# A change to a kernel

A Trainium2 kernel in raw Bass. Each change is traced through the code before it is run; then its result is given, and at the end why.

## The inputs

From the reference program:

~~~python
kernel_name = 'mk_xattn_seq_d1_seqx_r2_9a43aa'
~~~

The reference program's inputs, by name, type and shape:

~~~text
x: float32 [8, 512, 1024]
ctx_2048: float32 [8, 512, 1024]
mask_Bx1xSxS2_ff0: float32 [8, 1, 512, 512]
L0_xattn_Wq: float32 [1024, 1024]
L0_xattn_bq: float32 [1024]
L0_xattn_Wk: float32 [1024, 256]
L0_xattn_bk: float32 [256]
L0_xattn_Wv: float32 [1024, 256]
L0_xattn_bv: float32 [256]
L0_xattn_Wo: float32 [1024, 1024]
L0_xattn_bo: float32 [1024]
L0_xattn_gamma: float32 [1024]
L0_xattn_beta: float32 [1024]
~~~

## The kernel

This version passes the check below. Parts that the changes do not touch are left out, as marked.

~~~python
from contextlib import ExitStack
import concourse.bass as bass
from concourse import mybir
F32 = mybir.dt.float32
F32R = mybir.dt.float32r
ALU = mybir.AluOpType
ACT = mybir.ActivationFunctionType
P = 128
# ... lines 9 to 23 stand in the diff
        at.append((pos, len(at), entry))
    more = not (last and g == 7)
    mixed = 32 - HEAD - TAIL
    inner = 16 - HEAD - TAIL
    p2_at = list(range(HEAD)) + [HEAD + (mixed * (n + 1)) // (inner + 1) - 1 for n in range(inner)] + \
        list(range(32 - TAIL, 32))
# ... lines 30 to 35 stand in the diff
            put(x, "p1", i)
# ... lines 37 to 64 stand in the diff
            x = first + gap * d
# ... lines 66 to 101 stand in the diff
def prologue():
    at = [("x_load", 0, 0), ("x_load", 0, 1)] + [("w_load", k) for k in range(8)]
    at.append(("biases",))
    for src in range(2):
        if src == 1:
            at += [("x_load", src, 0), ("x_load", src, 1)]
        for d in range(8):
            if src == 0:
                at += [("w_split", d), ("w_load", d + 8)]
            at.append(("x_turn", src, d))
            if d + 2 < 8:
                at.append(("x_load", src, d + 2))
            at += [("x_hi", src, d), ("x_lo", src, d)]
            if d > 0:
                at.append(("mm", 4 * src, 3 * d - 3, 3 * d))
        at.append(("mm", 4 * src, 21, 24))
        if src == 0:
            at.append(("load_mask",))
            for k in range(8, 24):
                at.append(("w_split", k))
                if k + 8 < 24:
                    at.append(("w_load", k + 8))
        at += [("keep", 4 * src, 0), ("split", 4 * src, 0)]
        if src == 1:
            at.append(("load_stack",))
        for m in (range(1, 4) if src == 0 else range(5, 12)):
            at.append(("mm", m, 0, 24))
            at += [("keep", m, 0), ("split", m, 0)]
            if m in (5, 6):
                at += [("mask_turn", m - 5), ("mask_out", m - 5)]
            if m >= 6:
# ... lines 133 to 139 stand in the diff
    KV = wk.shape[1]
    HD = 32
    NG = KV // HD
    GH = D // KV
    KD = D // P
    LT, ST = L // P, S // P
    SCALE = float(HD) ** -0.5
    EPS = 1e-6
    NB = B
    assert (L, S, GH * HD, NG, KD) == (512, 512, P, 8, 8)
# ... lines 150 to 173 stand in the diff
        def sem(name):
            return stack.enter_context(nc.semaphore(name))
        def dram(name, shape, dt):
            return nc.dram_tensor(name, shape, dt, kind="Internal").ap()
        q_hi_d = dram("q_hi_d", [NB * NG, P, L], F32)
        q_lo_d = dram("q_lo_d", [NB * NG, P, L], F32)
        k_hi_d = dram("k_hi_d", [NB * 2, P, S], F32)
        k_lo_d = dram("k_lo_d", [NB * 2, P, S], F32)
        o_d = dram("o_d", [NB * NG, P, L], F32)
        r_d = dram("r_d", [NB * NG, GH, L], F32)
# ... lines 184 to 186 left out
        xT_hi = sb("xT_hi", [P, KD, L], F32R)
        xT_lo = sb("xT_lo", [P, KD, L], F32R)
        x_raw = sb("x_raw", [P, 2, L], F32)
        ident = sb("ident", [P, P], F32)
# ... lines 191 to 196 left out
        shift = sb("shift", [P, 2 * 4 * GH], F32R)
        shift_rows = sb("shift_rows", [2 * 4 * GH, P], F32R)
        vT_sb = sb("vT_sb", [P, 2, S], F32)
        sums = vT_sb[:, :, :].rearrange("p a s -> p (a s)")
        assert NG * NB * GH * L // P == 2 * S
        EARLY = NG * (NB - 1) * GH * L // P
        with ExitStack() as first_part:
            def sb1(name, shape, dt):
                return sb(name, shape, dt, first_part)
            mask_l = sb1("mask_l", [P, LT, S], F32)
            mask_s = sb1("mask_s", [P, ST, L], F32)
            probs = sb1("probs", [P, 8, L], F32)
            q_stack = [sb1(f"q_stack{i}", [98, GH, L], F32R) for i in range(2)]
            k_stack = [sb1(f"k_stack{i}", [98, S], F32R) for i in range(2)]
            v_sb = sb1("v_sb", [P, ST, KV], F32)
            part = sb1("part", [P, L], F32)
            part_hi = sb1("part_hi", [P, L], F32R)
            acc = sb1("acc", [P, GH, L], F32)
# ... lines 215 to 225 left out
        std = sb("std", [P, 1], F32)
        rstd = sb("rstd", [P, 1], F32)
        bank = [stack.enter_context(nc.psum_tensor(f"bank{i}", [P, 512], F32)) for i in range(8)]
        S, O_ps, R_ps, C = bank[0:4], bank[4], bank[5], bank[6:8]
        Y = bank[0:4]
        consts_ready = sem("consts_ready")
        biases_in = sem("biases_in")
        bias_scaled = sem("bias_scaled")
        w_in = [sem(f"w_in{i}") for i in range(8)]
        w_hi_done, w_lo_done = sem("w_hi_done"), sem("w_lo_done")
# ... lines 236 to 242 stand in the diff
        mask_in = sem("mask_in")
        stack_in = sem("stack_in")
        p1_done, max_done = sem("p1_done"), sem("max_done")
        neg_hi, neg_lo = sem("neg_hi"), sem("neg_lo")
        shift_in = sem("shift_in")
        p2_done, masked, exp_done = sem("p2_done"), sem("masked"), sem("exp_done")
        pv_done = sem("pv_done")
        acc_done, sum_done = sem("acc_done"), sem("sum_done")
        o_out, r_out, out_stored = sem("o_out"), sem("r_out"), sem("out_stored")
        wo_in = [sem("wo_in0"), sem("wo_in1")]
        wo_hi_done, wo_lo_done = sem("wo_hi_done"), sem("wo_lo_done")
        r_in, r_done, ri_stored = sem("r_in"), sem("r_done"), sem("ri_stored")
        rows_in = sem("rows_in")
        o_in = [sem(f"o_in{i}") for i in range(4)]
        normed, on_hi, on_lo = sem("normed"), sem("on_hi"), sem("on_lo")
        res_in = [sem("res_in0"), sem("res_in1")]
        res_bo = sem("res_bo")
        y_full, y_added = sem("y_full"), sem("y_added")
        y_stat, y_mv, y_std, y_rstd, y_cen = (sem(n) for n in ("y_stat", "y_mv", "y_std", "y_rstd", "y_cen"))
# ... lines 262 to 268 stand in the diff
        def wait(eng, s, value):
            if not (isinstance(value, int) and value <= 0):
                eng.wait_ge(s, value)
        def counted_ahead(eng, *values):
            for v in values:
                if not isinstance(v, int):
                    eng.lower_val(v)
        def walk(eng, do):
            for e in FIRST:
                do(-1, NG - 1, e)
            for g in range(NG):
                for e in STEPS[g]:
                    do(0, g, e)
            with eng.Fori(1, NB - 1) as t:
                for g in range(NG):
                    for e in STEPS[g]:
                        do(t, g, e)
            for g in range(NG):
                for e in LAST[g]:
                    do(NB - 1, g, e)
        def group(t, g):
            return NG * t + g
        def first(t, g):
# ... lines 292 to 307 stand in the diff
        def rows_of(a, part):
            cut = NG * (NB - 1)
            r = (a[0:cut] if part == 0 else a[cut:NG * NB]).rearrange("g h l -> (g h l)")
            return r.rearrange("(p f) -> p f", p=P)
        def halves(odd):
            if odd:
                return w_hi[:, :, D:D + 512], w_lo[:, :, D:D + 512]
            return xT_hi[:, :, :], xT_lo[:, :, :]
        block = stack.enter_context(nc.Block())
        @block.sync
        def _(sp):
# ... lines 319 to 323 left out
            def do(t, g, e):
                kind = e[0]
                if kind == "w_load":
                    k = e[1]
                    wait(sp, w_lo_done, k - 7)
                    for cols, src in w_piece(W_ORDER[k]):
                        sp.dma_start(probs[:, k % 8, cols], src).then_inc(w_in[k % 8], 16)
                elif kind == "biases":
                    with nc.allow_non_contiguous_dma(reason="bias columns, once"):
                        sp.dma_start(bq_c[:, :], bq.rearrange("(g p) -> p g", p=P)).then_inc(biases_in, 16)
                        sp.dma_start(bkv_c[:, 0:2], bk.rearrange("(g p) -> p g", p=P)).then_inc(biases_in, 16)
# ... lines 335 to 342 stand in the diff
                elif kind == "load_mask":
                    wait(sp, max_done, 128 * (t + 1))
                    sp.dma_start(mask_l[:, :, :], mask[t + 1, 0].rearrange("(a p) s -> p a s", p=P))\
                      .then_inc(mask_in, 16)
                elif kind == "split" and e[1] not in (2, 3) and not made_before(t, e):
                    m, nt = e[1], t - e[2]
                    sp.wait_ge(part_lo_done, split_no(nt, m))
                    hi_dst, lo_dst = (k_hi_d, k_lo_d) if m < 2 else (q_hi_d, q_lo_d)
                    row = 2 * (nt + 1) + m if m < 2 else NG * (nt + 1) + m - 4
                    sp.dma_start(hi_dst[row], part_hi[:, :].bitcast(F32)).then_inc(qk_stored, 16)
                    sp.dma_start(lo_dst[row], part[:, :]).then_inc(qk_stored, 16)
                elif kind == "load_stack":
                    G = group(t, g) + 1
                    b = (g + 1) % 2
                    nt, ng = (t, g + 1) if g + 1 < NG else (t + 1, 0)
                    counts = 16 * (G - 1), 32 * split_no(nt - 1, 4 + ng)
                    counted_ahead(sp, *counts)
                    wait(sp, p2_done, counts[0])
                    wait(sp, qk_stored, counts[1])
                    q_hi, q_lo = (a[G].rearrange("(h d) l -> d h l", h=GH) for a in (q_hi_d, q_lo_d))
                    kr = 2 * nt + ng // 4
                    k0 = HD * (ng % 4)
                    k_hi, k_lo = (a[kr][k0:k0 + HD, :] for a in (k_hi_d, k_lo_d))
                    for i, (q, k) in enumerate(((q_hi, k_hi), (q_lo, k_hi), (q_hi, k_lo))):
                        sp.dma_start(k_stack[b][HD * i:HD * (i + 1), :].bitcast(F32), k).then_inc(stack_in, 16)
                        sp.dma_start(q_stack[b][HD * i:HD * (i + 1), :, :].bitcast(F32), q).then_inc(stack_in, 16)
# ... lines 369 to 375 stand in the diff
                elif kind == "out_before" and not first(t, g):
# ... lines 377 to 383 stand in the diff
                    sp.dma_start(x_raw[:, n % 2, :], wo[(n // 2) * P:(n // 2 + 1) * P,
                                                        (n % 2) * 512:(n % 2 + 1) * 512]).then_inc(wo_in[n % 2], 16)
                elif kind == "recip":
                    sp.wait_ge(out_stored, 32 * NG * (NB - 1))
                    sp.dma_start(sums[:, 0:EARLY], rows_of(r_d, 0)).then_inc(r_in, 16)
                    sp.wait_ge(r_done, 1)
                    sp.dma_start(rows_of(ri_d, 0), sums[:, 0:EARLY]).then_inc(ri_stored, 16)
            def store_o(G):
                sp.wait_ge(o_out, G + 1)
                sp.dma_start(o_d[G], out_sb[:, :]).then_inc(out_stored, 16)
            def store_r(G):
                sp.wait_ge(r_out, G + 1)
                sp.dma_start(r_d[G], out_sb[0:P:HD, :]).then_inc(out_stored, 16)
# ... lines 397 to 404 left out
            def load_o(b, g):
                n = NG * b + g
                wait(sp, on_lo, n - 3)
# ... lines 408 to 411 left out
            def load_res(b, lt):
                T = LT * b + lt
                wait(sp, y_added, 2 * (T - 1))
                sp.dma_start(x_res[:, lt % 2, :], x[b, lt * P:(lt + 1) * P, :]).then_inc(res_in[lt % 2], 16)
            def store(b, lt):
                T = LT * b + lt
# ... lines 418 to 430 left out
            def batch_rows(b, more, further):
                for lt in range(LT):
# ... lines 433 to 451 left out
        def _(pool):
            nc.gpsimd.memset(ident[:, :], 0.0).then_inc(consts_ready, 1)
            nc.gpsimd.memset(ones[:, :], 1.0).then_inc(consts_ready, 1)
            nc.gpsimd.memset(eps_c[:, :], EPS).then_inc(consts_ready, 1)
            for i in range(2):
                pool.wait_ge(consts_ready, 3 + i)
                nc.gpsimd.memset(k_stack[i][96:98, :].bitcast(F32), 1.0).then_inc(consts_ready, 1)
            pool.wait_ge(consts_ready, 5)
            nc.gpsimd.affine_select(out=ident[:, :], in_=ident[:, :], compare_op=ALU.not_equal, fill=1.0, base=0,
                                    pattern=[[-1, P]], channel_multiplier=1).then_inc(consts_ready, 1)
            def do(t, g, e):
                kind = e[0]
                if kind == "split" and e[1] not in (2, 3) and not made_before(t, e):
# ... lines 465 to 488 stand in the diff
                d_hi, _ = halves(odd)
                pool.wait_ge(on_hi, n + 1)
                nc.gpsimd.tensor_tensor(d_lo[:, g, :], o_raw[:, g % 4, :], d_hi[:, g, :].bitcast(F32),
                                        ALU.subtract).then_inc(on_lo, 1)
            def residual(b, lt):
                T = LT * b + lt
                pool.wait_ge(res_in[lt % 2], 16 * (2 * b + lt // 2 + 1))
                nc.gpsimd.tensor_tensor(x_res[:, lt % 2, :], x_res[:, lt % 2, :], bo_b[:, :], ALU.add)\
                  .then_inc(res_bo, 1)
# ... lines 498 to 500 left out
            def batch_rows(b, odd, more):
                for lt in range(LT):
# ... lines 503 to 512 left out
        def _(act):
            def do(t, g, e):
                kind = e[0]
                if kind == "w_split":
                    k = e[1]
                    n = W_ORDER[k]
                    act.wait_ge(w_in[k % 8], 32 + 16 * (k // 8))
                    d, c = w_place(n)
                    nc.scalar.activation(w_hi[:, d, c:c + 512], probs[:, k % 8, :], ACT.Copy).then_inc(w_hi_done, 1)
                elif kind == "biases":
                    act.wait_ge(biases_in, 48)
                    nc.scalar.mul(bq_s[:, :], bq_c[:, :], SCALE).then_inc(bias_scaled, 1)
# ... lines 525 to 536 stand in the diff
                    else:
                        wait(act, qk_stored, 32 * (split_no(nt, m) - 1))
                        scale, bias = (1.0, bkv_c[:, m:m + 1]) if m < 2 else (SCALE, bq_s[:, m - 4:m - 3])
# ... lines 540 to 573 stand in the diff
                    out_r(group(t, g) - 1)
                elif kind == "wo_hi_lo":
# ... lines 576 to 583 stand in the diff
                nc.scalar.activation(out_sb[:, :], O_ps[:, :], ACT.Copy).then_inc(o_out, 1)
            def out_r(G):
                act.wait_ge(sum_done, G + 1)
# ... lines 587 to 592 stand in the diff
                n = NG * b + g
                d_hi, _ = halves(odd)
                act.wait_ge(normed, n + 1)
                wait(act, y_full, 8 * (b - 1) if not (isinstance(b, int) and b == 0) else 0)
                nc.scalar.activation(d_hi[:, g, :], o_raw[:, g % 4, :], ACT.Copy).then_inc(on_hi, 1)
            def root(b, lt):
                T = LT * b + lt
                act.wait_ge(y_mv, T + 1)
                nc.scalar.activation(std[:, :], mean_var[:, 1:2], ACT.Sqrt, bias=eps_c[:, :]).then_inc(y_std, 1)
            for g in range(NG):
                hi(0, g, 0)
            def batch_rows(b, odd, more):
                for lt in range(LT):
# ... lines 606 to 616 left out
        @block.vector
        def _(dve):
            def do(t, g, e):
                kind = e[0]
                if kind == "w_split":
                    k = e[1]
                    dve.wait_ge(w_hi_done, k + 1)
                    d, c = w_place(W_ORDER[k])
                    nc.vector.tensor_tensor(w_lo[:, d, c:c + 512], probs[:, k % 8, :],
# ... lines 626 to 634 stand in the diff
                    h, lt = i // 4, i % 4
                    if i == 0:
                        dve.wait_ge(mask_in, 16 * (t + 2) if g == 7 else 16 * (t + 1))
                    counted_ahead(dve, n + 1)
                    dve.wait_ge(w_hi_done, 24)
                    dve.wait_ge(p1_done, n + 1)
                    nc.vector.tensor_tensor_reduce(out=S[e[2]][:, :], in0=S[e[2]][:, :], in1=mask_l[:, lt, :],
                                                   scale=1.0, scalar=LOWEST, op0=ALU.add, op1=ALU.max,
                                                   accum_out=row_max[:, i:i + 1]).then_inc(max_done, 1)
# ... lines 644 to 652 stand in the diff
                                                   in1=shift[:, 0:16].bitcast(F32), op0=ALU.mult, op1=ALU.subtract)\
                      .then_inc(neg_lo, 1)
                elif kind == "p2":
                    i = e[1]
# ... lines 657 to 663 stand in the diff
                elif kind == "recip":
                    dve.wait_ge(r_in, 16)
                    nc.vector.reciprocal(sums[:, 0:EARLY], sums[:, 0:EARLY]).then_inc(r_done, 1)
            walk(dve, do)
            dve.wait_ge(r_in, 32)
            nc.vector.reciprocal(sums[:, EARLY:], sums[:, EARLY:]).then_inc(r_done, 1)
            def norm(b, g):
                n = NG * b + g
                dve.wait_ge(o_in[g % 4], 80 * (2 * b + g // 4 + 1))
# ... lines 673 to 676 left out
            def rows(b, lt):
                T = LT * b + lt
                i = lt % 2
                dve.wait_ge(res_bo, T + 1)
                for c in range(2):
                    dve.wait_ge(y_full, 2 * T + c + 1)
                    nc.vector.tensor_tensor(y_sb[:, i, c * 512:(c + 1) * 512], Y[2 * i + c][:, :],
                                            x_res[:, i, c * 512:(c + 1) * 512], ALU.add).then_inc(y_added, 1)
# ... lines 685 to 691 left out
                wait(dve, z_stored[i], 16 * (2 * b + lt // 2))
                nc.vector.scalar_tensor_tensor(out=z_sb[:, i, :], in0=y_sb[:, i, :], scalar=mean_var[:, 0:1],
                                               in1=gamma_b[:, :], op0=ALU.subtract, op1=ALU.mult).then_inc(y_cen, 1)
# ... lines 695 to 698 left out
                nc.vector.scalar_tensor_tensor(out=z_sb[:, i, :], in0=z_sb[:, i, :], scalar=rstd[:, :],
                                               in1=beta_b[:, :], op0=ALU.mult, op1=ALU.add).then_inc(z_done, 1)
            def batch_rows(b, more):
                for lt in range(LT):
# ... lines 703 to 705 left out
                    rows(b, lt)
            batch_rows(0, True)
            with dve.Fori(1, NB - 1) as b:
                batch_rows(b, True)
            batch_rows(NB - 1, False)
        @block.tensor
        def _(pe):
            pe.wait_ge(consts_ready, 6)
            def do(t, g, e):
# ... lines 715 to 727 stand in the diff
                    col = D + m * P if m < 4 else (m - 4) * P
# ... lines 729 to 739 stand in the diff
                        xx = (xT_hi, xT_lo, xT_hi)[part]
                        mm = nc.tensor.matmul(C[c][:, :], w[:, d, col:col + P], xx[:, d, :],
                                              start=(n == 0), stop=(n == 23))
                    if b == 24:
# ... lines 744 to 778 stand in the diff
                    i = e[1]
                    b = g % 2
# ... lines 781 to 787 stand in the diff
                    pv(t, group(t, g), g, e[1])
                elif kind == "sums_before" and not first(t, g):
# ... lines 790 to 812 stand in the diff
                mm.then_inc(pv_done, 1)
            def sums_over_keys(t, G, g):
# ... lines 815 to 821 stand in the diff
                mm.then_inc(sum_done, 1)
            walk(pe, do)
            pv(NB - 1, NB * NG - 1, NG - 1, 3)
            sums_over_keys(NB, NB * NG - 1, NG - 1)
            pe.wait_ge(wo_lo_done, 16)
            def batch_rows(b, odd):
                d_hi, d_lo = halves(odd)
                pe.wait_ge(on_lo, NG * (b + 1))
                for lt in range(LT):
                    T = LT * b + lt
                    i = lt % 2
                    for c in range(2):
                        if isinstance(b, int) and b == 0 and lt < 2:
                            pe.wait_ge(exp_done, 16 * NG * NB)
                            pe.wait_ge(max_done, 16 * NG * NB)
                        else:
                            pe.wait_ge(y_added, 2 * (T - 2) + c + 1)
                        for k in range(KD):
                            for n, (o, w) in enumerate(((d_hi, w_lo), (d_lo, w_hi), (d_hi, w_hi))):
                                mm = nc.tensor.matmul(Y[2 * i + c][:, :], o[:, k, lt * P:(lt + 1) * P],
                                                      w[:, k, c * 512:(c + 1) * 512],
                                                      start=(k == 0 and n == 0), stop=(k == KD - 1 and n == 2))
                        mm.then_inc(y_full, 1)
# ... lines 845 to 851 left out
def kernel(**inputs):
# ... lines 853 to 858 left out
    for name in _INS:
        a = _np.ascontiguousarray(inputs[name])
        arrays[f"in_{name}_dram"] = a
        args.append(nc.dram_tensor(f"in_{name}_dram", a.shape, _mybir.dt.from_np(a.dtype), kind="ExternalInput").ap())
    shape = inputs["x"].shape
    args.append(nc.dram_tensor("out_0_dram", shape, _mybir.dt.float32, kind="ExternalOutput").ap())
# ... lines 865 to 867 left out
~~~

## The check

Each version is built for the chip and then run in the instruction-level simulator with its race detector on. The run must end, and the outputs must be finite and agree with the reference within bounds. A version can fail by a data race, a semaphore race, a deadlock, NaN or inf, wrong values, a read of memory that it has not written, or a refusal by the build. The simulator fills memory that was never written with NaN and refuses most reads of bytes that still belong to an earlier tile.

## Change 1, to the kernel above

~~~diff
--- before.py
+++ after.py
@@ -9,15 +9,17 @@
 LOWEST = -3.4028234e38
 HEAD, TAIL = 5, 7
 FILL = 8
+EXP_LAG = 1.5
+SHIFT = (0.6, 1.6)
 PROJECT = {1: range(24, 60), 2: range(60, 96), 4: range(120, 162), 5: range(162, 204),
            6: range(204, 246), 7: range(246, 288)}
 def places(count):
-    return [2.2 + 29.3 * n / (count - FILL) for n in range(count - FILL)] + [31.8] * FILL
+    return [1.2 + 30.3 * n / (count - FILL) for n in range(count - FILL)] + [31.8] * FILL
 def finished(g):
-    if g in PROJECT:
-        at = places(len(PROJECT[g]))
-        return [(n // 24, at[n - PROJECT[g][0]]) for n in PROJECT[g] if n % 24 == 23]
-    return []
+    if g in (0, 3):
+        return [(4 * (g // 3), 31.8)]
+    at = places(len(PROJECT[g]))
+    return [(n // 24, at[n - PROJECT[g][0]]) for n in PROJECT[g] if n % 24 == 23]
 def timeline(g, project, last):
     at = []
     def put(pos, *entry):
@@ -30,6 +32,11 @@
     p1_at = [pos for pos in range(32) if pos not in p2_at]
     for i, x in enumerate(p2_at):
         put(x, "p2", i)
+        if x + EXP_LAG < 32:
+            put(x + EXP_LAG, "exp", i, 0)
+    for i, x in enumerate(p2_at):
+        if x + EXP_LAG >= 32:
+            put(x + EXP_LAG - 32, "exp", i, 1)
     if more:
         put(-0.5, "load_stack")
         for i, x in enumerate(p1_at):
@@ -37,28 +44,28 @@
         put(p1_at[-1] + 0.4, "shift_neg")
         put(p2_at[-TAIL] + SHIFT[0], "shift_turn")
         put(p2_at[-TAIL] + SHIFT[1], "shift_out")
-    put(p2_at[1] + 0.1, "pv_before")
-    put(p2_at[2] + 0.1, "out_before")
-    put(p2_at[3] + 0.1, "sums_before")
-    put(p2_at[3] + 3.1, "sums_out_before")
     for st in range(3):
-        put(p2_at[4 * st + 5] + 0.1, "pv", st)
+        put(PV[st], "pv", st)
+    put(PV[3], "pv_before")
+    put(PV[3] + 0.4, "out_before")
+    put(SUMS[0], "sums_before")
+    put(SUMS[1], "sums_out_before")
     if g == 0:
         for j in range(2):
-            put(1.3 + j, "v_turn", j)
-            put(2.2 + j, "v_out", j)
+            put(2.6 + 1.9 * j, "v_turn", j)
+            put(3.8 + 1.0 * j, "v_out", j)
         for st in (2, 3):
-            put(p2_at[3] + 3.6 + 2 * (st - 2), "mask_turn", st)
-            put(p2_at[3] + 4.5 + 2 * (st - 2), "mask_out", st)
+            put(MASK[0] + 2.5 * (st - 2), "mask_turn", st)
+            put(MASK[0] + 0.2 + 2.5 * (st - 2), "mask_out", st)
     if g == 7 and more:
         put(-0.7, "load_mask")
         for st in (0, 1):
-            put(14.6 + 4 * st, "mask_turn", st)
-            put(16.6 + 4 * st, "mask_out", st)
+            put(MASK[1] + 4 * st, "mask_turn", st)
+            put(MASK[1] + 0.2 + 4 * st, "mask_out", st)
     if project and g in (0, 3):
         src = g // 3
-        first = 4.0 if g == 0 else 2.0
-        gap = (31.0 - first - 2) / 8
+        first = TURNS[src]
+        gap = (27.0 - first) / 7
         for d in range(2):
             put(-0.4, "x_load", src, d)
         for d in range(8):
@@ -66,36 +73,53 @@
             put(x, "x_turn", src, d)
             if d + 2 < 8:
                 put(x + 0.01, "x_load", src, d + 2)
-            put(x + 1.0, "x_hi", src, d)
-            put(x + 1.5, "x_lo", src, d)
-            put(min(x + 3.6, 31.8), "mm", 4 * src, 3 * d, 3 * d + 3)
+            put(x + 0.2, "x_hi", src, d)
+            put(x + X_LO, "x_lo", src, d)
+            put(min(x + 4.6, 31.8), "mm", 4 * src, 3 * d, 3 * d + 3)
     if project and g in PROJECT:
         where, steps = places(len(PROJECT[g])), PROJECT[g]
         for n in range(0, len(steps), 2):
             put(where[n], "mm", steps[n] // 24, steps[n] % 24, steps[n] % 24 + 2)
-    for m, x in ([(4 * (g // 3), 31.8)] if g in (0, 3) else finished(g)):
-        if project and x < 30:
-            put(x + 0.7, "keep", m, 0)
-            put(x + 1.4, "split", m, 0)
-    pg = (g - 1) % 8
-    for m, x in ([(4 * (pg // 3), 31.8)] if pg in (0, 3) else finished(pg)):
-        if (project or g == 0) and x >= 30:
-            put(0.6, "keep", m, 1 if g == 0 else 0)
-            put(1.2, "split", m, 1 if g == 0 else 0)
+    if project:
+        for m, x in finished(g):
+            if x < 30:
+                put(x + 0.2, "keep", m, 0)
+                put(x + 1.4, "split", m, 0)
+    if project or g == 0:
+        for m, x in finished((g - 1) % 8):
+            if x >= 30:
+                put(0.2, "keep", m, 1 if g == 0 else 0)
+                put(1.2, "split", m, 1 if g == 0 else 0)
     if last and g in (1, 2, 3, 4):
         for n in range(4):
-            put(4.5 + 7 * n, "wo_hi_lo", 4 * (g - 1) + n)
+            k = 4 * (g - 1) + n
+            if k == 0:
+                put(0.3, "wo_load", 0)
+                put(0.3, "wo_load", 1)
+            put(4.5 + 7 * n, "wo_hi_lo", k)
+            if k + 2 < 16:
+                put(6.5 + 7 * n, "wo_load", k + 2)
     if last and g == 5:
         put(3.5, "recip", 0)
-    return with_banks([e for _, _, e in sorted(at, key=lambda x: (x[0], x[1]))])
-SHIFT = (0.6, 1.6)
-def with_banks(entries):
-    got, seen = [], []
+    return with_banks([e for _, _, e in sorted(at, key=lambda x: (x[0], x[1]))], 0 if g == 0 else 2)
+PV = (7.4, 20.4, 31.4, 3.6)
+SUMS = (8.4, 10.0)
+MASK = (5.5, 14.6)
+TURNS = (9.5, 2.5)
+X_LO = 1.3
+def with_banks(entries, start):
+    got, seen, bank = [], [], {}
+    made = {"exp": "p2", "x_hi": "x_turn", "x_lo": "x_turn", "mask_out": "mask_turn"}
     for e in entries:
-        if e[0] in ("p1", "p2"):
+        if e[0] in ("p1", "p2", "x_turn", "mask_turn"):
             n = len(seen)
-            got.append((e[0], e[1], n % 4, seen[n - 4] if n >= 4 else None))
-            seen.append((e[0], e[1]))
+            bank[e] = (start + n) % 4
+            got.append(e + (bank[e], seen[n - 4] if n >= 4 else ("before", n)))
+            seen.append(e)
+        elif e[0] == "exp":
+            got.append(e + ((start - 4 + e[1] - 12) % 4 if e[2] else bank[("p2", e[1])],))
+        elif e[0] in made:
+            got.append(e + (bank[(made[e[0]],) + e[1:]],))
         else:
             got.append(e)
     return got
@@ -133,7 +157,7 @@
                 at += [("p1", i) for i in range(4 * (m - 6), min(4 * (m - 5), 16))]
             if m == 9:
                 at += [("shift_neg",), ("shift_turn",), ("shift_out",)]
-    return with_banks(at)
+    return with_banks(at, 2)
 def attention_kernel(nc, x, ctx, mask, wq, bq, wk, bk, wv, bv, wo, bo, gamma, beta, out):
     B, L, D = x.shape
     S = ctx.shape[1]
@@ -150,24 +174,6 @@
     STEPS = [timeline(g, True, False) for g in range(NG)]
     LAST = [timeline(g, False, True) for g in range(NG)]
     FIRST = prologue()
-    def uses(steps, c):
-        got = []
-        for g, step in enumerate(steps):
-            for e in step:
-                if c < 2 and e[0] == "mm" and e[2] == 0 and e[1] % 2 == c:
-                    got.append(("mm", e[1]))
-                elif c == 1 and e[0] in ("x_turn", "v_turn") or c == 2 and e[0] == "mask_turn":
-                    got.append(e)
-                elif c == 2 and e[0] == "shift_turn":
-                    got.append((e[0], g if len(steps) > 1 else NG - 1))
-        return got
-    FIRST_USES = [uses([FIRST], c) for c in range(3)]
-    BODY_USES = [uses(STEPS, c) for c in range(3)]
-    def use(t, c, key):
-        if isinstance(t, int) and t < 0:
-            return FIRST_USES[c].index(key) + 1
-        order = uses(LAST, c) if isinstance(t, int) and t == NB - 1 else BODY_USES[c]
-        return len(FIRST_USES[c]) + len(BODY_USES[c]) * t + order.index(key) + 1
     with ExitStack() as stack:
         def sb(name, shape, dt, where=stack):
             return where.enter_context(nc.sbuf_tensor(name, shape, dt))
@@ -236,7 +242,9 @@
         x_in = [sem("x_in0"), sem("x_in1")]
         c_full = [sem("c_full0"), sem("c_full1")]
         c_free = [sem("c_free0"), sem("c_free1")]
-        turn_done, turn_out = sem("turn_done"), sem("turn_out")
+        x_turned, v_turned, mask_turned, shift_turned = (sem(n) for n in ("x_turned", "v_turned", "mask_turned",
+                                                                         "shift_turned"))
+        x_lo_done, v_out, mask_out, shift_out = (sem(n) for n in ("x_lo_done", "v_out", "mask_out", "shift_out"))
         x_hi_done = sem("x_hi_done")
         part_hi_done, part_lo_done = sem("part_hi_done"), sem("part_lo_done")
         qk_stored = sem("qk_stored")
@@ -262,7 +270,7 @@
         z_done = sem("z_done")
         z_stored = [sem("z_stored0"), sem("z_stored1")]
         SPLITS = [0, 1, 4, 5, 6, 7, 8, 9, 10, 11]
-        def x_hi_no(t, src, d):
+        def x_no(t, src, d):
             return 2 * KD * (t + 1) + KD * src + d + 1
         def split_no(t, m):
             return 10 * (t + 1) + SPLITS.index(m) + 1
@@ -292,16 +300,8 @@
             return isinstance(t, int) and t == 0 and g == 0
         def made_before(t, e):
             return isinstance(t, int) and t == 0 and e[2] == 1
-        def use_of_turn(t, src, d):
-            if d >= 2:
-                return use(t, 1, ("x_turn", src, d - 2))
-            if src == 1:
-                return use(t, 1, ("x_turn", 0, d + 6))
-            if isinstance(t, int) and t < 0:
-                return 0
-            return use(t - 1, 1, ("x_turn", 1, d + 6))
-        def mask_use(t, st):
-            return use(t - 1 if st < 2 else t, 2, ("mask_turn", st))
+        def tile_no(t, m):
+            return 6 * (t + 1) + m // 2 + 1
         W_ORDER = list(range(16, 24)) + list(range(16))
         def w_place(n):
             return (n // 2, (n % 2) * 512) if n < 16 else (n - 16, D)
@@ -335,8 +335,7 @@
                         sp.dma_start(bkv_c[:, 2:4], bv.rearrange("(g p) -> p g", p=P)).then_inc(biases_in, 16)
                 elif kind == "x_load":
                     src, d = e[1], e[2]
-                    before = use_of_turn(t, src, d)
-                    wait(sp, c_full[1], before)
+                    wait(sp, x_turned, x_no(t, src, d) - 2)
                     dram_in = (ctx, x)[src][t + 1].rearrange("(a p) d -> p a d", p=P)[:, :, d * P:(d + 1) * P]
                     sp.dma_start(x_raw[:, d % 2, :].rearrange("p (a d) -> p a d", a=LT), dram_in)\
                       .then_inc(x_in[d % 2], 16)
@@ -369,7 +368,7 @@
                 elif kind == "shift_out":
                     G = group(t, g) + 1
                     b = (g + 1) % 2
-                    wait(sp, turn_out, use(t, 2, ("shift_turn", g)))
+                    wait(sp, shift_out, G + 1)
                     for r in range(2):
                         sp.dma_start(q_stack[b][96 + r:97 + r, :, :].bitcast(F32),
                                      shift_rows[16 * r:16 * (r + 1), :].bitcast(F32)).then_inc(shift_in, 16)
@@ -377,7 +376,7 @@
                     store_o(group(t, g) - 1)
                 elif kind == "sums_out_before" and not first(t, g):
                     store_r(group(t, g) - 1)
-                elif kind == "wo_hi_lo":
+                elif kind == "wo_load":
                     n = e[1]
                     if n >= 2:
                         sp.wait_ge(wo_lo_done, n - 1)
@@ -465,24 +464,26 @@
                     pool.wait_ge(part_hi_done, split_no(t - e[2], e[1]))
                     nc.gpsimd.tensor_tensor(part[:, :], part[:, :], part_hi[:, :].bitcast(F32), ALU.subtract)\
                       .then_inc(part_lo_done, 1)
-                elif kind == "p2" and e[1] >= 4:
-                    i = e[1]
-                    G = group(t, g)
-                    st, h = i // 4, i % 4
-                    if st == 1 and h == 0:
-                        wait(pool, sum_done, G)
-                    if st >= 2:
-                        pool.wait_ge(acc_done, 12 * G + 4 * (st - 2) + h + 1)
-                    pool.wait_ge(exp_done, 16 * G + i + 1)
-                    nc.gpsimd.tensor_tensor(acc[:, h, :], probs[:, h, :] if st == 1 else acc[:, h, :],
-                                            probs[:, 4 * (st % 2) + h, :], ALU.add).then_inc(acc_done, 1)
+                elif kind == "exp" and e[1] >= 4 and not (first(t, g) and e[2]):
+                    add_up(group(t, g) - e[2], e[1])
                 elif kind == "wo_hi_lo":
                     n = e[1]
                     pool.wait_ge(wo_hi_done, n + 1)
                     k, c = n // 2, (n % 2) * 512
                     nc.gpsimd.tensor_tensor(w_lo[:, k, c:c + 512], x_raw[:, n % 2, :],
                                             w_hi[:, k, c:c + 512].bitcast(F32), ALU.subtract).then_inc(wo_lo_done, 1)
+            def add_up(G, i):
+                st, h = i // 4, i % 4
+                if st == 1 and h == 0:
+                    wait(pool, sum_done, G)
+                if st >= 2:
+                    pool.wait_ge(acc_done, 12 * G + 4 * (st - 2) + h + 1)
+                pool.wait_ge(exp_done, 16 * G + i + 1)
+                nc.gpsimd.tensor_tensor(acc[:, h, :], probs[:, h, :] if st == 1 else acc[:, h, :],
+                                        probs[:, 4 * (st % 2) + h, :], ALU.add).then_inc(acc_done, 1)
             walk(pool, do)
+            for i in range(16 - int(EXP_LAG), 16):
+                add_up(NB * NG - 1, i)
             def lo(b, g, odd):
                 n = NG * b + g
                 _, d_lo = halves(odd)
@@ -525,12 +526,12 @@
                     act.wait_ge(bias_scaled, 1)
                 elif kind == "x_hi":
                     src, d = e[1], e[2]
-                    act.wait_ge(c_full[1], use(t, 1, ("x_turn", src, d)))
-                    nc.scalar.activation(xT_hi[:, d, :], C[1][:, :], ACT.Copy).then_inc(x_hi_done, 1)
+                    act.wait_ge(x_turned, x_no(t, src, d))
+                    nc.scalar.activation(xT_hi[:, d, :], S[e[3]][:, :], ACT.Copy).then_inc(x_hi_done, 1)
                 elif kind == "keep" and not made_before(t, e):
                     m, nt = e[1], t - e[2]
                     c = m % 2
-                    act.wait_ge(c_full[c], use(nt, c, ("mm", m)))
+                    act.wait_ge(c_full[c], tile_no(nt, m))
                     if m in (2, 3):
                         nc.scalar.activation(vT_sb[:, m - 2, :], C[c][:, :], ACT.Identity, bias=bkv_c[:, m:m + 1])\
                           .then_inc(c_free[c], 1)
@@ -540,34 +541,28 @@
                         nc.scalar.activation(part[:, :], C[c][:, :], ACT.Identity, scale=scale, bias=bias)\
                           .then_inc(c_free[c], 1)
                 elif kind == "split" and e[1] not in (2, 3) and not made_before(t, e):
-                    act.wait_ge(c_free[e[1] % 2], use(t - e[2], e[1] % 2, ("mm", e[1])))
+                    act.wait_ge(c_free[e[1] % 2], tile_no(t - e[2], e[1]))
                     nc.scalar.activation(part_hi[:, :], part[:, :], ACT.Copy).then_inc(part_hi_done, 1)
                 elif kind == "v_out":
                     j = e[1]
-                    act.wait_ge(c_full[1], use(t, 1, ("v_turn", j)))
+                    act.wait_ge(v_turned, 2 * t + j + 1)
                     wait(act, pv_done, 4 * NG * t)
                     nc.scalar.activation(v_sb[:, :, j * P:(j + 1) * P],
-                                         C[1][:, :].rearrange("p (s d) -> p s d", s=ST), ACT.Copy)\
-                      .then_inc(c_free[1], 1)
+                                         R_ps[:, :].rearrange("p (s d) -> p s d", s=ST), ACT.Copy)\
+                      .then_inc(v_out, 1)
                 elif kind == "mask_out":
                     st = e[1]
-                    act.wait_ge(turn_done, use(t, 2, ("mask_turn", st)))
                     nt = t + 1 if g == 7 else t
+                    act.wait_ge(mask_turned, 4 * nt + st + 1)
                     wait(act, masked, 128 * nt - 16 + 4 * st + 4 if not (isinstance(nt, int) and nt == 0) else 0)
-                    nc.scalar.activation(mask_s[:, st, :], R_ps[:, :], ACT.Copy).then_inc(turn_out, 1)
+                    nc.scalar.activation(mask_s[:, st, :], S[e[2]][:, :], ACT.Copy).then_inc(mask_out, 1)
                 elif kind == "shift_out":
                     G = group(t, g) + 1
-                    act.wait_ge(turn_done, use(t, 2, ("shift_turn", g)))
+                    act.wait_ge(shift_turned, G + 1)
                     wait(act, shift_in, 32 * G)
-                    nc.scalar.activation(shift_rows[:, :], R_ps[0:32, 0:P], ACT.Copy).then_inc(turn_out, 1)
-                elif kind == "p2":
-                    i = e[1]
-                    n = 16 * group(t, g) + i
-                    act.wait_ge(masked, n + 1)
-                    wait(act, pv_done, 4 * group(t, g) + i // 4 - 1)
-                    st, h = i // 4, i % 4
-                    wait(act, acc_done, 12 * group(t, g) + (h - 7, h - 3, h + 1, h + 1)[st])
-                    nc.scalar.activation(probs[:, i % 8, :], S[e[2]][:, :], ACT.Exp).then_inc(exp_done, 1)
+                    nc.scalar.activation(shift_rows[:, :], R_ps[0:32, 0:P], ACT.Copy).then_inc(shift_out, 1)
+                elif kind == "exp" and not (first(t, g) and e[2]):
+                    exp(group(t, g) - e[2], e[1], e[3])
                 elif kind == "out_before" and not first(t, g):
                     out_o(group(t, g) - 1)
                 elif kind == "sums_out_before" and not first(t, g):
@@ -576,8 +571,14 @@
                     n = e[1]
                     act.wait_ge(wo_in[n % 2], 16 * (n // 2 + 1))
                     k, c = n // 2, (n % 2) * 512
-                    act.wait_ge(c_full[1], use(NB - 2, 1, ("mm", 11)))
+                    act.wait_ge(c_full[1], tile_no(NB - 2, 11))
                     nc.scalar.activation(w_hi[:, k, c:c + 512], x_raw[:, n % 2, :], ACT.Copy).then_inc(wo_hi_done, 1)
+            def exp(G, i, bank_no):
+                act.wait_ge(masked, 16 * G + i + 1)
+                st, h = i // 4, i % 4
+                wait(act, pv_done, 4 * G + st - 1)
+                wait(act, acc_done, 12 * G + (h - 7, h - 3, h + 1, h + 1)[st])
+                nc.scalar.activation(probs[:, i % 8, :], S[bank_no][:, :], ACT.Exp).then_inc(exp_done, 1)
             def out_o(G):
                 act.wait_ge(pv_done, 4 * (G + 1))
                 wait(act, out_stored, 32 * G)
@@ -587,6 +588,8 @@
                 act.wait_ge(out_stored, 32 * G + 16)
                 nc.scalar.activation(out_sb[:, :], R_ps[:, :], ACT.Copy).then_inc(r_out, 1)
             walk(act, do)
+            for i in range(16 - int(EXP_LAG), 16):
+                exp(NB * NG - 1, i, (2 + i) % 4)
             out_o(NB * NG - 1)
             out_r(NB * NG - 1)
             def hi(b, g, odd):
@@ -626,9 +629,9 @@
                                             w_hi[:, d, c:c + 512].bitcast(F32), ALU.subtract).then_inc(w_lo_done, 1)
                 elif kind == "x_lo":
                     src, d = e[1], e[2]
-                    dve.wait_ge(x_hi_done, x_hi_no(t, src, d))
-                    nc.vector.tensor_tensor(xT_lo[:, d, :], C[1][:, :], xT_hi[:, d, :].bitcast(F32),
-                                            ALU.subtract).then_inc(c_free[1], 1)
+                    dve.wait_ge(x_hi_done, x_no(t, src, d))
+                    nc.vector.tensor_tensor(xT_lo[:, d, :], S[e[3]][:, :], xT_hi[:, d, :].bitcast(F32),
+                                            ALU.subtract).then_inc(x_lo_done, 1)
                 elif kind == "p1":
                     i = e[1]
                     n = 16 * (group(t, g) + 1) + i
@@ -644,9 +647,7 @@
                 elif kind == "shift_neg":
                     G = group(t, g) + 1
                     dve.wait_ge(max_done, 16 * (G + 1))
-                    if not (isinstance(t, int) and t < 0):
-                        pt, pg = (t, g - 1) if g > 0 else (t - 1, NG - 1)
-                        dve.wait_ge(turn_done, use(pt, 2, ("shift_turn", pg)))
+                    wait(dve, shift_turned, G)
                     nc.vector.tensor_scalar(shift[:, 0:16], row_max[:, :], -1.0, None, ALU.mult).then_inc(neg_hi, 1)
                     dve.wait_ge(neg_hi, G + 1)
                     nc.vector.scalar_tensor_tensor(out=shift[:, 16:32], in0=row_max[:, :], scalar=-1.0,
@@ -657,7 +658,7 @@
                     st = i // 4
                     n = 16 * group(t, g) + i
                     if g == 0 and i % 4 == 0:
-                        dve.wait_ge(turn_out, mask_use(t, st))
+                        dve.wait_ge(mask_out, 4 * t + st + 1)
                     dve.wait_ge(p2_done, n + 1)
                     nc.vector.tensor_tensor(S[e[2]][:, :], S[e[2]][:, :], mask_s[:, st, :], ALU.add)\
                       .then_inc(masked, 1)
@@ -715,13 +716,12 @@
                 kind = e[0]
                 if kind == "x_turn":
                     src, d = e[1], e[2]
-                    n = use(t, 1, e)
                     pe.wait_ge(x_in[d % 2], 16 * (8 * (t + 1) + 4 * src + d // 2 + 1))
-                    wait(pe, c_free[1], n - 1)
+                    bank_free(t, g, e)
                     for a in range(LT):
-                        mm = nc.tensor.transpose(C[1][:, a * P:(a + 1) * P], x_raw[:, d % 2, a * P:(a + 1) * P],
-                                                 ident[:, :])
-                    mm.then_inc(c_full[1], 1)
+                        mm = nc.tensor.transpose(S[e[-2]][:, a * P:(a + 1) * P],
+                                                 x_raw[:, d % 2, a * P:(a + 1) * P], ident[:, :])
+                    mm.then_inc(x_turned, 1)
                 elif kind == "mm":
                     m, a, b = e[1], e[2], e[3]
                     c = m % 2
@@ -729,11 +729,11 @@
                     if a == 0:
                         if isinstance(t, int) and t == -1 and m == 4:
                             pe.wait_ge(w_lo_done, 24)
-                        wait(pe, c_free[c], use(t, c, ("mm", m)) - 1)
+                        wait(pe, c_free[c], tile_no(t, m) - 1)
                     if m in (0, 4):
                         if isinstance(t, int) and t == -1 and m == 0:
                             pe.wait_ge(w_lo_done, a // 3 + 1)
-                        pe.wait_ge(c_free[1], use(t, 1, ("x_turn", m // 4, a // 3)))
+                        pe.wait_ge(x_lo_done, x_no(t, m // 4, a // 3))
                     for n in range(a, b):
                         d, part = n // 3, n % 3
                         w = (w_lo, w_hi, w_hi)[part]
@@ -744,35 +744,38 @@
                         mm.then_inc(c_full[c], 1)
                 elif kind == "v_turn":
                     j = e[1]
-                    n = use(t, 1, e)
-                    wait(pe, c_free[1], n - 1)
-                    pe.wait_ge(c_free[j % 2], use(t - 1, j % 2, ("mm", 2 + j)))
+                    if j == 0:
+                        pe.wait_ge(shift_out, NG * t + 1)
+                        wait(pe, r_out, NG * t - 1)
+                    else:
+                        pe.wait_ge(v_out, 2 * t + 1)
+                    pe.wait_ge(c_free[j % 2], tile_no(t - 1, 2 + j))
                     for s in range(ST):
-                        mm = nc.tensor.transpose(C[1][:, s * P:(s + 1) * P], vT_sb[:, j, s * P:(s + 1) * P],
+                        mm = nc.tensor.transpose(R_ps[:, s * P:(s + 1) * P], vT_sb[:, j, s * P:(s + 1) * P],
                                                  ident[:, :])
-                    mm.then_inc(c_full[1], 1)
-                elif kind in ("mask_turn", "shift_turn"):
-                    n = use(t, 2, e if kind == "mask_turn" else (kind, g))
-                    wait(pe, turn_out, n - 1)
-                    wait(pe, r_out, group(t, g))
-                    if kind == "mask_turn":
-                        st = e[1]
-                        if st == 0:
-                            pe.wait_ge(mask_in, 16 * (t + 2))
-                        for a in range(LT):
-                            mm = nc.tensor.transpose(R_ps[:, a * P:(a + 1) * P],
-                                                     mask_l[:, a, st * P:(st + 1) * P], ident[:, :])
-                    else:
-                        pe.wait_ge(neg_lo, group(t, g) + 2)
-                        mm = nc.tensor.transpose(R_ps[0:32, 0:P], shift[:, :].bitcast(F32), ident[:, :])
-                    mm.then_inc(turn_done, 1)
+                    mm.then_inc(v_turned, 1)
+                elif kind == "mask_turn":
+                    st = e[1]
+                    if st == 0:
+                        pe.wait_ge(mask_in, 16 * (t + 2))
+                    bank_free(t, g, e)
+                    for a in range(LT):
+                        mm = nc.tensor.transpose(S[e[-2]][:, a * P:(a + 1) * P],
+                                                 mask_l[:, a, st * P:(st + 1) * P], ident[:, :])
+                    mm.then_inc(mask_turned, 1)
+                elif kind == "shift_turn":
+                    G = group(t, g) + 1
+                    wait(pe, r_out, G - 1)
+                    pe.wait_ge(neg_lo, G + 1)
+                    nc.tensor.transpose(R_ps[0:32, 0:P], shift[:, :].bitcast(F32), ident[:, :])\
+                      .then_inc(shift_turned, 1)
                 elif kind == "p1":
                     i = e[1]
                     b = (g + 1) % 2
                     h, lt = i // 4, i % 4
                     if i == 0:
                         pe.wait_ge(stack_in, 96 * (group(t, g) + 2))
-                    score_bank_free(t, g, e)
+                    bank_free(t, g, e)
                     nc.tensor.matmul(S[e[2]][:, :], q_stack[b][0:96, h, lt * P:(lt + 1) * P], k_stack[b][0:96, :],
                                      start=True, stop=True).then_inc(p1_done, 1)
                 elif kind == "p2":
@@ -781,7 +784,7 @@
                     st, h = i // 4, i % 4
                     if i == 0:
                         pe.wait_ge(shift_in, 32 * (group(t, g) + 1))
-                    score_bank_free(t, g, e)
+                    bank_free(t, g, e)
                     nc.tensor.matmul(S[e[2]][:, :], k_stack[b][0:98, st * P:(st + 1) * P], q_stack[b][0:98, h, :],
                                      start=True, stop=True).then_inc(p2_done, 1)
                 elif kind == "pv":
@@ -790,23 +793,27 @@
                     sums_over_keys(t, group(t, g) - 1, (g - 1) % NG)
                 elif kind == "pv_before" and not first(t, g):
                     pv(t, group(t, g) - 1, (g - 1) % NG, 3)
-            def score_bank_free(t, g, e):
+            def bank_free(t, g, e):
                 G = group(t, g)
-                if e[3] is not None:
-                    if e[3][0] == "p1":
-                        pe.wait_ge(max_done, 16 * (G + 1) + e[3][1] + 1)
-                    else:
-                        pe.wait_ge(exp_done, 16 * G + e[3][1] + 1)
+                had = e[-1]
+                if had[0] == "p1":
+                    pe.wait_ge(max_done, 16 * (G + 1) + had[1] + 1)
+                elif had[0] == "p2":
+                    pe.wait_ge(exp_done, 16 * G + had[1] + 1)
+                elif had[0] == "x_turn":
+                    pe.wait_ge(x_lo_done, x_no(t, had[1], had[2]))
+                elif had[0] == "mask_turn":
+                    pe.wait_ge(mask_out, 4 * (t + 1 if g == NG - 1 else t) + had[1] + 1)
                 elif first(t, g):
-                    pe.wait_ge(max_done, 12 + e[2] + 1)
+                    pe.wait_ge(max_done, 12 + had[1] + 1)
                 elif not (isinstance(t, int) and t < 0):
-                    pe.wait_ge(exp_done, 16 * G - 4 + e[2] + 1)
+                    pe.wait_ge(exp_done, 16 * G - 4 + had[1] + 1)
             def pv(t, G, g, st):
                 pe.wait_ge(exp_done, 16 * G + 4 * st + 4)
                 if st == 0:
                     wait(pe, o_out, G)
                     if g == 0:
-                        pe.wait_ge(c_free[1], use(t, 1, ("v_turn", 1)))
+                        pe.wait_ge(v_out, 2 * t + 2)
                 for h in range(GH):
                     mm = nc.tensor.matmul(O_ps[HD * h:HD * (h + 1), :], v_sb[:, st, HD * g:HD * (g + 1)],
                                           probs[:, 4 * (st % 2) + h, :], start=(st == 0), stop=(st == ST - 1))
@@ -815,7 +822,9 @@
                 pe.wait_ge(acc_done, 12 * (G + 1))
                 wait(pe, r_out, G)
                 if not (isinstance(t, int) and t == NB):
-                    pe.wait_ge(turn_out, use(t if g < NG - 1 else t - 1, 2, ("shift_turn", g)))
+                    pe.wait_ge(shift_out, G + 2)
+                    if g == NG - 1:
+                        pe.wait_ge(v_out, 2 * t + 2)
                 for h in range(GH):
                     mm = nc.tensor.matmul(R_ps[HD * h:HD * (h + 1), :], ones[:, :], acc[:, h, :],
                                           start=True, stop=True)
~~~

### Trace

1. The hunks, in order.
   - Constants: EXP_LAG, SHIFT moved up, `places` from 1.2; `finished` covers g 0 and 3.
   - `timeline`: new "exp" entries, moved pv/sums/turn/keep/split places, separate "wo_load", start bank 0 for g 0, else 2.
   - `with_banks`: x_turn and mask_turn take S banks; exp, x_hi, x_lo, mask_out inherit one. `prologue` starts at bank 2.
   - `uses`/`use` removed; counters x_no, tile_no. turn_done/turn_out become x_turned, v_turned, mask_turned, shift_turned, x_lo_done, v_out, mask_out, shift_out.
   - Pool: add_up follows exp. ACT: exp, x_hi, v_out from R_ps, mask_out from S. DVE: x_lo, p2, shift_neg waits. PE: bank_free, v_turn in R_ps, sums_over_keys.

2. Is the bank rotation continuous across steps? Every step has 16 p2 and 16 p1 (with more). Prologue: 16 x_turn + 2 mask_turn + 16 p1 = 34, start 2, so the next is (2+34)%4 = 0, which is g=0's start. g=0: 32 + mask_turn 2,3 + 8 x_turn = 42, 42%4=2, next start 2. g=1,2: 32, stay 2. g=3: 40, stay 2. g=7: 34 from 2 gives 0. The body closes. LAST g=0: 32+2=34 gives 2; LAST g=7: 16 p2 only. Rotation holds.

3. What do the last four uses of each step hold? bank_free for "before" with n<4 waits exp_done 16G-4+n+1, meaning the previous step's last four uses were p2 12..15. TAIL=7: p2_at ends at 25..31, and p1 lies below 25. mask_turn at MASK positions 5.5, 8.0, or 14.6, 18.6; x_turn last at 27.0 in g 0 and 3: first + gap*7 = 27. If x_turn 7 lies at 27.0, then after it come p2 at 27 (entry order tie), 28, 29, 30, 31. p2_at[-7:] = 25..31; p2 12..15 are at 28..31. So the last four are p2 12..15 in bank order. With floats near 27.0 the x_turn precedes 28. Good. For the prologue, the last four are p1 12..15: first(t,g) waits max_done 13+n. Good.

4. Is the end bank formula of exp correct? With e[2]=1 the bank is (start-4+e[1]-12)%4: p2 12 sits at start-4 of the next. Which p2 are carried? x+1.5>=32 means x>=30.5, only x=31, i.e. i=15; x=30 gives 31.5 <32. Tail: `range(16 - int(1.5), 16)` is 15 only. exp bank of 15: (start-1)%4, right. Tail exp bank (2+i)%4 for 15 = 1: LAST g=7 starts at 2, p2 15 is n=15, (2+15)%4=1. Correct. Position of carried exp: 0.5.

5. Does PE's wait on exp_done in bank_free deadlock with lag order? PE n=0 waits exp 12 of G-1, fine; n=3 waits exp 15, issued at ACT position 0.5, before any ACT item dependent on later PE? ACT items at -0.7..0.5: keep at 0.2 waits c_full of the previous step's mm at 31.8: issued by PE in the previous step. Fine. But does PE in the previous step reach them without needing ACT's 0.5 entries? PE "pv" at PV[2]=31.4 st 2 needs exp 0..11, done. mm at 31.8 for a new tile needs c_free. x_turn: x_lo_done. All earlier.

6. ACT at 0.5 exp 15 needs pv_done 4G+2 for st 3 (`4 * G + st - 1`): pv 0 and 1 of G, at 7.4 and 20.4. Those need only exp 0..7. Positions for exp st: p2_at computation: HEAD 5, mixed 20, inner 4: 5+(20*(n+1))//5-1 = 8,12,16,20. p2_at = 0..4, 8,12,16,20, 25..31. exp i at +1.5: exp 7 at 17.5 before pv 1 at 20.4; exp 3 at 4.5 before 7.4; exp 11 (p2_at 27) at 28.5 before pv 2 at 31.4. pv_before at 3.6 needs exp 15 at 0.5. Exp 8 (20→21.5) needs pv 0; exp 12 (28→29.5) needs pv 1 at 20.4; exp 4 (8→? p2_at[5]=8, i=4 is position 4, exp at 5.5) needs pv_done 4G: pv_before of G-1 at 3.6. PE at 3.6 precedes p2 needing it. exp 0 needs pv_done 4G-1, i.e. G-1's pv 2 at 31.4. Fine. probs slots 4..7 were read by pv 3: waited. Closed.

7. acc_done waits in exp (h+1 with st 2 and 3). exp st=0: 12G+h-7: accumulated st=2 of G-1 (index 4+h), so 12(G-1)+5+h. Correct: 12G-12+4+h+1 = 12G+h-7. st=1: h-3 is st 3 of G-1. st=2: h+1 is the add for st 1, reading probs h. st 3: h+1 also covers the st 1 add, which reads slot 4+h. Does the st 1 add of h wait for `sum_done, G`? Pool add 4 of G waits sums of G-1 (sum_done count G). PE issues sums_before at 8.4 in step G. exp 8 at 21.5 needs acc from Pool, fine. sums_over_keys waits acc_done 12G, from exp 15 at 0.5. ACT before 8.4: exp 4 (5.5), exp st 1 h-3 needs G-1 adds, complete. Fine.

8. v_turn in R_ps: t>=0, g=0 at 2.6 and 4.5. j=0 waits shift_out NG*t+1 and r_out NG*t-1. In g=0 the order is v_turn 0 (2.6), v_out 0 (3.8), v_turn 1 (4.5), v_out 1 (4.8), sums_before 8.4, sums_out 10.0, shift_turn later. Last R_ps user before: step g=7 of t-1 has sums of G=8t-2 at 8.4, out_r(8t-2) giving r_out 8t-1, then shift_turn at 25.6 for group 8t. The v_turn wait r_out NG*t-1 matches; shift_out count for group index 8t is 8t+1. Matches. v_out 1 to sums: at g=0, sums_over_keys is called as sums_over_keys(t, G-1, (g-1)%NG), so its g is NG-1 exactly when the step is 0, and it waits `v_out, 2 * t + 2`. Matches. At t=0, g=0 the sums are skipped. Then g=1's sums has g=0 and waits shift_out G+2 = 2, the shift for group 1 made in step 0 after v_out 1. Is that shift_turn ordered after v_out 1 at t=0? shift_turn waits r_out G-1 = 0, which is no wait, and neg_lo 2. PE pv(t,...,g=0, st=0) at 7.4 waits v_out 2t+2, earlier on the PE queue than shift_turn at 25.6. Ordered.

9. shift_turn for step G-1 waits r_out G-1: in step g (group G-1) sums was for G-2, r_out count G-1. Right. sums of G-1 in the next step wait shift_out G+1: call passes G'=G-1, G'+2=G+1. shift_out count after group G's shift is G+1. Right. shift_neg: `wait(dve, shift_turned, G)` before rewriting shift. Good. At LAST g=7, `more` is false, so no shift; the final sums uses t==NB. LAST g=7's sums_before is for G=8NB-2, waits shift_out 8NB: done in g=6. Good.

10. Sums reading r_out order: sums_out_before at 10.0 on ACT; out_r waits sum_done G+1. out_sb is shared: out_o waits out_stored 32G, out_r waits 32G+16. SP: store_o at 4.0, store_r at 10.0. load_stack at -0.5 on SP waits p2_done 16(G-1); shift_out on SP at 26.6 waits shift_out. Any cycle? SP at -0.5 waits qk_stored from its own earlier queue stores: 32*split_no(nt-1, 4+ng).

11. Split timing: q tile 4+ng must be made before load_stack of (t, g+1). For body step g of t the tiles built are for t+1. load_stack at g=7 for (t+1,0) needs split_no(t,4)=10(t+1)+3; splits 0,1,4 finish: m=4 from g=3 at 31.8, split in g=4 at 1.2; m 1 in g=2 (n 47). Fine, and later tiles sit in order 0,1,4,5,...,11 as needed: SPLITS order. m=11 ends n=287 in g=7, FILL at 31.8, split in next g=0. But load_stack at g=6 of t+1 needs it, later. m=5 (n=143) in g=4, 6 in g=5 (n=167) early. split_no monotonic. Good.

12. Could `finished` lose a tile? g=1: n=24..59, tile 1 ends 47, index 23 of 36, count-FILL=28: 1.2+30.3*23/28=26.1 <30, keep 26.3. g=2: 60..95, tile 2 ends 71 (index 11), tile 3 ends 95 at 31.8, kept in g=3 at 0.2. g=4: 120..161, ends 143 (index 23 of 34: 21.7). g=5: 162..203, ends 167 (5), 191 (29: 27.0). g=6: 204..245, 215 (11), 239 (35: index≥34, 31.8). Tile 9 is then kept in g=7. g=7: 246..287, 263 (17: 16.4), 287 at 31.8. In LAST, project false: only g=0 keeps m=11. Mm pairs: entry at where[n] covers two steps; 23 odd lies with the pair starting at index 22, fine since issued earlier.

13. keep after the mm position: g=5's m=6 split at +1.4, next keep must wait qk_stored of the previous split. Does mm of tile m+2 deadlock? c_free waits tile_no-1 for the same parity: tile_no = 6(t+1)+m//2+1 counts m of one parity. Even m 0,2,...,10: six. In prologue t=-1: m=0 is 1 and m 1 is 1. But the prologue's order is m 0..3, then 4, 5..11: matches. keep's made_before covers the first g=0. c_free[c] is now incremented only by keep, once per tile. c_full likewise.

14. Bank C hazards: C[1] formerly took transposes; now only mm. x_turn to S banks: x_turn's bank_free at t=-1: n<4 entries, "before": the last branch is skipped as t<0; first(t,g) needs t==0. Fine, nothing before. In prologue, walk passes g=NG-1, t=-1, so G=-1: p1 count in bank_free 16*0+..., right; mask_out count 4*(t+1)+st+1 = st+1. mask_out for st 0,1: nt = 0, mask_turned st+1. For g=0: nt=t, 4t+3, 4t+4. Right. mask_out on ACT waits `masked, 128*nt-16+4*st+4`: last step group 8nt-1's p2 for st 0 (i 0..3) done, masked 16(8nt-1)+4. For st 2,3 executed in g=0 it awaits 128t-4, 128t. Fine. For st 1 at g=7, MASK[1]+4=18.6: p2 4..7 of g=7 by 16. mask_out at 18.8 OK. st 0 at 14.6: p2 0..3 done.

15. mask_s use: DVE p2 g=0 st 2 (i=8 at 20, actually p2_at[8]=20) waits mask_out 4t+3; issued at MASK[0]+0.2 = 5.7 and 8.2. Good. Does mask_turn st 0 in g=7 wait for mask_in 16(t+2); load_mask at -0.7 in g=7 waits max_done 128(t+1): at g=7 step start, p1 of group 8t+7 done, count 16(8t+8)=128(t+1). Right. And mask_l reads by mask_turn st 2,3 of the previous mask finish in g=0. DMA overwrite of mask_l is ordered after them? max_done 128(t+1) comes after p1s that PE issued after mask_turns and their mask_out via bank_free. Closed. DVE p1 in g=7 waits mask_in at i=0.

16. x_turn in g=0: positions 9.5 + 2.5*d to 27. x_load waits x_turned x_no-2. x_no(t,1,0)-2 = the sixteen-step count: 16(t+1)+9-2 = 16(t+1)+7, i.e. src 0 d=6 turned. Right: slot 0. x_hi ACT at x+0.2, x_lo at x+1.3. xT_hi[d] overwritten by src 1 (g=3) while mm of src 0 tiles 0..3 still read? PE reads xT for m 0..3 until g=2's end (n=95, 31.8); g=3 x_turn at 2.5 comes later on PE, x_hi waits x_turned. PE matmuls start and complete in program order by the Trainium skill, so x_turned implies earlier reads finished. Likewise g=0: tile 11's mm at g=7 31.8 precede. The simulator's detector may only count same-engine order, which the semaphore chain gives.

17. x_lo write: x_lo reads S[bank] after x_hi_done; bank_free waits x_lo_done for x_turn. x_hi also done by then. mm with m=0 or 4 waits x_lo_done x_no(t, m//4, a//3). Position x+4.6, fine: prologue's "mm" 3d-3 order waits on d-1.

18. Engine order cycles with x_turn: PE at 27 x_turn; following p2 that reuse the bank four uses later wait x_lo_done. In g=0 around 9.5..27, uses: each 1.0 unit a p1/p2 plus x_turn every 2.5; four uses later is about 2.9 units. x_lo at DVE +1.3, exp at +1.5, fewer than 2.8: is every release in its engine queue ahead of things depending on later PE? For ACT: exp i at x+1.5 preceded only by entries at ≤x+1.5, depending on PE entries ≤ their position. PE at y depends on releases for a use at about y-2.86 on average. With x_turn uses at 9.5, 12, 14.5, 17, 19.5, 22, 24.5, 27, plus mask_turn 5.5, 8.0. Window of 4 uses: at 12 use {12 slot, x_turn 12}, e.g. sequence 9, 9.5, 10, 11, 12: use at 12 reuses 9.5's... 4 earlier than 12 (first) is 9; 4 earlier than x_turn 12 is 9.5, gap 2.5 ; 14.5 after 12, 12', 13, 14: gap 2.5 or so; 14: four earlier: 13, 12', 12, 11. The minimum gap is about 2: sequence 17, 17', 18, 19, 19.5: 19.5 reuses 17 (gap 2.5); 19 reuses 16. Release of p2 at +1.5, x_lo +1.3, all less than 2.5. No cycle from S. Mask region 5, 5.5, 6, 7, 8, 8.0: fine.

19. p1 release: max on DVE at the same position. DVE p2 with masked at the same place, and DVE x_lo waits x_hi at x+0.2. ACT at x+0.2 may be behind exp at ≤x+0.2 needing masked from DVE p2 at ≤x-1.3. No cycle. v_out at 3.8 on ACT waits pv_done 4*NG*t: pv_before at 3.6, which needs exp 15 at 0.5. PE order: v_turn 0 at 2.6, pv_before 3.6, v_turn 1 at 4.5 waits v_out 0, ACT 3.8. PE v_turn 0's r_out NG*t-1 was issued at 10.0 in g=7. ACT before 3.8: keep (0.2), exp 15 (0.5), split (1.2), exp 0 (1.5), 1, 2 (3.5). Fine. Also vT_sb keep rewriting: keep m=2 writes vT_sb in g=2 after v_turned by PE order via c_full. Good.

20. out_o at 4.0 on ACT waits pv_done 4(G+1), pv_before 3.6. pv st 0 at 7.4 waits o_out G. out_o waits out_stored 32G: store_r of the prior at SP 10.0. SP shift_out at 26.6 waits ACT shift_out; ACT at 26.6 waits shift_in 32G, i.e. earlier DMAs. SP split at 1.2 waits part_lo_done; Pool split at 1.2 behind add_up 15 at 0.5 waits acc and exp 15. Pool add 4 at 5.5 waits sum_done G, PE 8.4. Pool entries between 5.5 and the sum: splits at most later. PE before 8.4: needs exp of ≤ about 5; exp 4 needs acc h-3 of G-1. Splits on Pool stalled there: one, in g=5. Mm at ≤8.4 needing c_free: keep waits qk_stored of an earlier split; a split between 5.5 and 8.4 in g=5 (m=6: 1.2+30.3*5/34=5.66, split at 7.06): Pool behind add 4, waits PE sums 8.4, no dependence back before 8.4. Next keep is far. g=2 m=2 has no split. Closed.

21. wo_load: k=0,1 at 0.3 in LAST g=1. x_raw slot was last read by x_turn in the body, and wo_in[n%2] counts. SP waits wo_lo_done n-1 for n>=2; load k+2 at 6.5+7n follows wo_hi_lo k at 4.5+7n. k=15 has no load; loads run 0..15. Is x_raw overwritten before the transposes read it? SP's earlier waits: load_stack p2_done 16(G-1) in LAST g=1 covers p2 after x_turn. w_hi cols 0..1023 written by ACT while c_full tile 11 waited: `tile_no(NB - 2, 11)` = 6(NB-1)+6 = 6NB, all tiles. Pool w_lo follows.

22. Wait values through Fori: tile_no, x_no, and `wait(act, masked, 128*nt-16+...)` with t as loop value take linear expressions. `counted_ahead` in DVE p1 and SP unaltered. Register pressure from many expression waits is not described; the Trainium skill does not say. `wait(pe, r_out, NG*t-1)` at t=0 is -1, skipped; in Fori t≥1. `wait(act, pv_done, ...)` for exp with G-e[2]: G=8t+g-1; fine. For t=1.., g=0: 8t-1.

23. Does any wait go unmet by direct order, a bank collision? Each S bank has one owner chain; PE reuse waits the last reader. p2's S: PE write, DVE masked, ACT exp, chained. R_ps shared by shift (rows 0..32) and v/sums chained. out_r of group 8t-1 for R_ps vs shift_turn: r_out G-1 waited. One check: v_turn 0 at t≥1 versus sums of 8t-1: before. Tail: PE Y into banks 0..3 waits exp_done 128NB and max_done. max_done reaches 16*NG*NB (prologue 16 plus). Good. Tail ACT exp 15 then out_o; Pool add_up 15; PE pv st 3. All present.

24. Other removed waits: the old mask_turn/v_turn waits on c_free are replaced. shift_turn formerly waited on `turn_out`; now consecutive shift_turns: the previous shift_out is waited by sums between them (shift_out G+2). For step 0 at t=0 sums is skipped: shift_turn for group 1 follows the v_turn 0 wait on shift_out 1. Closed. DVE shift rewriting at first(t=-1): G=0, no wait. SP out_before store_o of G-1: waits o_out. The row_max rewrite by p1 in the next step follows shift_neg on DVE; neg_lo read of row_max is guarded by shift_in via p2's order, unaltered.

25. Weighing: no count disagrees and no queue order closes a cycle. The riskiest new access is v_turn into R_ps, closed by `pe.wait_ge(shift_out, NG * t + 1)`, r_out and the v_out waits in sums_over_keys. Lines left out and register use leave some doubt. The forecast is a pass.

Verdict before the run: it passes the check (chance of passing: 80 in 100).

### Result

The version passed the check.

## Why change 1 passed

A near version deadlocked:

~~~text
DeadlockException: Deadlock detected!
simulate(): machine quiescent with 7 timeline(s) still parked — deadlock:
  Core 0: PE waits for ACT, ACT waits for PE.
  The program has branches, so an instruction said to be still to come may never run.
  Core 0: PE is stuck at I-10774 (EventSemaphore, just before kernel.py:754): v_out (Sem124) is 2 and must be >= 3. ACT I-3846 (Activation, kernel.py:550) would add 1, but ACT is stuck at it; 3 more instructions would add to it.
[cut]
~~~

From that version to this one:

~~~diff
--- before.py
+++ after.py
@@ -53,6 +53,6 @@
     if g == 0:
         for j in range(2):
-            put(1.3 + 1.5 * j, "v_turn", j)
-            put(1.5 + 1.5 * j, "v_out", j)
+            put(2.6 + 1.9 * j, "v_turn", j)
+            put(3.8 + 1.0 * j, "v_out", j)
         for st in (2, 3):
             put(MASK[0] + 2.5 * (st - 2), "mask_turn", st)
~~~

The easiest place to break was the ring at g=0 between `v_turn`, `v_out` and `pv_before`. PE's `v_turn` 1 waits `v_out` at `2 * t + 1`. ACT's `v_out` 0, which supplies it, runs `wait(act, pv_done, 4 * NG * t)`, because it overwrites `v_sb`. The last of those `pv_done` counts comes from PE's own `pv_before`, at `PV[3]` = 3.6. So `pv_before` must stand before `v_turn` 1 in PE's queue.

In the passing version `put(2.6 + 1.9 * j, "v_turn", j)` puts `v_turn` at 2.6 and 4.5, around 3.6, and `v_out` comes at 3.8 and 4.8. ACT's exp 15, at 0.5, already lets `pv_before` run.

The near version had `v_turn` at 1.3 and 2.8 and `v_out` at 1.5 and 3.0. PE stopped at `v_turn` 1 with `pv_before` still behind it. The message fits t=1: `v_out` is 2 and must be >= 3, and ACT is stuck at I-3846, which would add 1. The printed part of the message does not name ACT's wait; by the code it is `pv_done` at 32, with 31 reached, since `v_turn` 0, which supplies the `v_turned` count, stands before PE's stop. At t=0 that wait is 0 and is skipped.

The rule, a wait whose increment lies later in the waiter's own queue chain never ends, comes from the code, with the message confirming the PE and ACT cycle.

On a chip. No chip run of this version is shown, and a pass in the simulator leaves that open.

The trace in hindsight. The forecast was right. Step 19 decided it: it lists `v_turn` 0 at 2.6, `pv_before` at 3.6, `v_turn` 1 at 4.5, and ACT's `v_out` at 3.8 behind exp 15 at 0.5. Step 25 named `v_turn` into `R_ps` as riskiest and cited its other waits; the order in step 19 is what the near version lacked.

Step 11 is false in "m 1 in g=2 (n 47)": n=47 lies in `range(24, 60)`, so g=1, as step 12 has it. Step 3 is false in "after it come p2 at 27 (entry order tie)": the p2 entry is put first, so the tie places it before the x_turn, and the last four uses are still p2 12 to 15. Step 18's "The minimum gap is about 2" holds, though the sequences it lists reach only 2.5: at g=0 the p1 at 10 reuses the bank of the p2 at 8, with the mask_turn at 8.0, the p1 at 9 and the x_turn at 9.5 between them, and releases at 1.3 and 1.5 still fit. Step 24 is false in "the old mask_turn/v_turn waits on c_free" for mask_turn: the removed code shows it waiting on `turn_out` and `r_out`.

Step 22 left register use of the loop expressions open; the pass settles that this version builds.

To carry over. When transposes are moved in a static per-engine order, trace each semaphore ring at a trip where its waits are nonzero, and check that the increment a later instruction needs comes from work placed earlier in the same queue.
